# A change to a kernel

A Trainium2 kernel in raw Bass. Each change is traced through the code before it is run; then its result is given, and at the end why.

## The inputs

The reference program's inputs, by name, type and shape:

~~~text
x: float32 [4, 256, 128]
ctx_1024: float32 [4, 256, 128]
mask_1x1xSxS2_ik0: int32 [1, 1, 256, 256]
mask_BxS2_bk0: bool [4, 256]
L0_xattn_w_q: float32 [128, 128]
L0_xattn_b_q: float32 [128]
L0_xattn_w_k: float32 [128, 128]
L0_xattn_b_k: float32 [128]
L0_xattn_w_v: float32 [128, 128]
L0_xattn_b_v: float32 [128]
L0_xattn_w_o: float32 [128, 128]
L0_xattn_b_o: float32 [128]
L0_ffn_classifier_weight: float32 [40, 128]
L0_ffn_e_score_correction_bias: float32 [40]
L0_ffn_gate_up_proj: float32 [40, 128, 128]
L0_ffn_down_proj: float32 [32, 128, 64]
L1_xattn_Wq: float32 [128, 128]
L1_xattn_bq: float32 [128]
L1_xattn_Wk: float32 [128, 128]
L1_xattn_bk: float32 [128]
L1_xattn_Wo: float32 [128, 128]
L1_xattn_bo: float32 [128]
L1_ffn_scale: float32 [128]
L1_ffn_centroids: float32 [8, 128]
L1_ffn_up_w: float32 [8, 128, 512]
L1_ffn_down_w: float32 [8, 256, 128]
~~~

## The kernel

This version passes the check below. Parts that the changes do not touch are left out, as marked.

~~~python
import math
from contextlib import ExitStack
import numpy as np
import concourse.bass as bass
from concourse import mybir
F32 = mybir.dt.float32
F32R = mybir.dt.float32r
BF16 = mybir.dt.bfloat16
I32 = mybir.dt.int32
U8 = mybir.dt.uint8
ALU = mybir.AluOpType
ACT = mybir.ActivationFunctionType
AX = mybir.AxisListType
P = 128
B, S, D = 4, 256, 128
T = B * S
TILES = T // P
QT = S // P
H0, DK = 16, 8
PAIRS = H0 // 2
# ... lines 21 to 25 left out
UNITS = 16
CHUNK = UNITS * P
GROUPS, GT = 2, 512
MASKED = -float(2 ** 30)
# ... lines 30 to 84 left out
                  "oproj1": (4, 4, 3, 3), "norm3": (5, 4, 3, 4), "skip": (5, 5, 5, 5), "xb1": (5, 5, 5, 5), "xT4": (7, 7, 7, 7),
                  "dist": (8, 8, 8, 8), "rank": (11, 11, 9, 8), "rows": (11, 11, 11, 9), "xb2": (17, 17, 17, 17)},
                 {"xb0": (0, 0, 0, 0), "xb1": (1, 1, 1, 1), "xb2": (5, 5, 5, 5)})
# ... lines 88 to 94 stand in the diff
        for name, at in PREP.items():
            if b > 1 and s == PAIRS * (b - 2) + at:
                tasks.append((name, b))
        if s == PAIRS * (b + 1) - 1:
            tasks.insert(0, ("maxT", b))
        tasks += tail_tasks(s, b)
    return tasks
def tail_tasks(s, b):
    return [(name, b) for name, at in TAIL.items() if s == PAIRS * b + B_START + PAIRS + 1 + at]
# ... lines 104 to 119 left out
def build(nc, x, ctx_t, ctx_tok, mask_q, mask_k, pad, small, rows, experts, ident, rope, sort, fill, out):
    with ExitStack() as ctx:
        def sb(name, shape, dt=F32):
            return ctx.enter_context(nc.sbuf_tensor(name, shape, dt))
        def sem(name):
            return ctx.enter_context(nc.semaphore(name))
        psum = ctx.enter_context(nc.psum_tensor("psum", [P, 8, 512], F32))
        row_blocks = [nc.dram_tensor(f"row_blocks{g}", [BLOCKS * P, ROW], F32, kind="Internal").ap() for g in range(GROUPS)]
        route = nc.dram_tensor("route", [E_ROUTED, T], F32, kind="Internal").ap()
        qk_scratch = nc.dram_tensor("qk_scratch", [B, 2, 2, 2, DK * PAIRS, S], F32, kind="Internal").ap()
        x_in = sb("x_in", [P, TILES, D])
# ... lines 131 to 139 left out
        id32 = sb("id32", [P, P])
# ... lines 141 to 144 left out
        maskb = sb("maskb", [P, 2, QT, S], BF16)
        allmasked = sb("allmasked", [P, QT])
        iddiag = sb("iddiag", [P, QT, P])
        ones16 = iddiag[0:1, 0, 0:P // 2].bitcast(BF16)
        ones = sb("ones", [P, P])
        padneg = sb("padneg", [P, B, S], BF16)
        late = sb("late", [P, 4096])
        raw = late[:, 0:2048].rearrange("p (a n) -> p a n", a=2)
        ctxT = late[:, 3072:4096]
# ... lines 154 to 157 left out
        rot = early[:, 4096:6144].rearrange("p (n t i q) -> p n t i q", n=2, t=2, i=2)
        qk = sb("qk", [P, 2, S])
        parts = sb("parts", [P, 2048], F32R)
# ... lines 161 to 166 stand in the diff
        maxrow = sb("maxrow", [16, 2, S], F32R)
        pvT = sb("pvT", [P, QUADS, S])
        maskq_i = pvT[:, :, :].bitcast(I32).rearrange("p (m t) k -> p m t k", m=2)
        rden = sb("rden", [P, 2, H0])
        ctxn = sb("ctxn", [P, 2, QT, D])
        pad8 = ctxn[:, 0, :, :].rearrange("p t d -> p (t d)").bitcast(U8)
# ... lines 173 to 214 left out
        all16 = sb("all16", [P, P], BF16)
# ... lines 216 to 232 left out
        so_n, so_first, so_end = so[:, 248:256], so[:, 256:264], so[:, 264:272]
        so_expert = so[:, 276:276 + BLOCKS]
        in_x, in_x1, in_xrest, in_ctx0, in_ctx, in_qkw, in_small, in_ident, in_rope, in_ropek, in_mask, in_rows, in_pad, in_late = (
# ... lines 236 to 241 stand in the diff
        scratch_q = [sem(f"scratch_q{b}") for b in range(B)]
        stack_in = [sem(f"stack_in{b}") for b in range(B)]
        maxrow_in = [sem(f"maxrow_in{b}") for b in range(B)]
        out_done = sem("out_done")
        route_out = [sem(f"route_out{b}") for b in range(B)]
        wb_in = [sem(f"wb_in{i}") for i in range(WB_ROOMS)]
        in_sort, rows_out, out_rows = (sem(n) for n in ("in_sort", "rows_out", "out_rows"))
        filled = [sem(f"filled{g}") for g in range(GROUPS)]
        blocks_in = [[sem(f"blocks_in{g}{c}") for c in range(3)] for g in range(GROUPS)]
        place_ready, weight_ready, token_ready = (sem(n) for n in ("place_ready", "weight_ready", "token_ready"))
        blk_u, blk_h, blk_y, blk_xhi, blk_silu, blk_hid, blk_turned, blk_out = (
            sem(n) for n in ("blk_u", "blk_h", "blk_y", "blk_xhi", "blk_silu", "blk_hid", "blk_turned", "blk_out"))
        dve_self, pool_self = sem("dve_self"), sem("pool_self")
        misc_full, misc_dve, misc_act = sem("misc_full"), sem("misc_dve"), sem("misc_act")
        consts_ready, masks_ready, norm_stats, normed = (sem(n) for n in ("consts_ready", "masks_ready", "norm_stats", "normed"))
        maxes_read = sem("maxes_read")
        hidden_ready, up_read, nm1_ready, dve_consts, qk_ready, x4_ready = (
            sem(n) for n in ("hidden_ready", "up_read", "nm1_ready", "dve_consts", "qk_ready", "x4_ready"))
        csum_done, cls_ready = sem("csum_done"), sem("cls_ready")
        rw_ready, skip_normed, rms_ready, shift_ready = (
            sem(n) for n in ("rw_ready", "skip_normed", "rms_ready", "shift_ready"))
        rstd_ready, qks_ready, pool_consts, wsplit, acc4_ready = (
            sem(n) for n in ("rstd_ready", "qks_ready", "pool_consts", "wsplit", "acc4_ready"))
        exps_done, pv_evicted, act_exp_rt, silu_ready, y_evicted, whi_ready, xsq_done, xsc_ready, qhi_ready = (
            sem(n) for n in ("exps_done", "pv_evicted", "act_exp_rt", "silu_ready", "y_evicted",
                             "whi_ready", "xsq_done", "xsc_ready", "qhi_ready"))
        notfull_done, scores_max, scores_exp, pv_done, gates_done, ups_done, y_done = (
            sem(n) for n in ("notfull_done", "scores_max", "scores_exp", "pv_done", "gates_done", "ups_done", "y_done"))
        def gate_bank(n):
            return psum[:, (0, 1, 4)[n % 3], :]
        def small_w(name):
# ... lines 273 to 278 stand in the diff
            return 0 if t + B_START >= A_SLOTS and t % 2 == 1 else 2
        def a_bank(s):
# ... lines 281 to 285 left out
        for s in range(SLOTS):
            for name, b in slot_tasks(s):
                if name == "vproj" and 2 <= b + 1 < B:
                    LN_ORDER.append((0, b + 1))
                if name == "oproj":
                    LN_ORDER.append((1, b))
        for u in range(UNITS):
            for name, b in unit_tasks(u, 1):
                if name == "oproj":
                    LN_ORDER.append((1, b))
# ... lines 296 to 298 left out
        def _(sp):
            def x_batches(lo, hi, signal):
                sp.dma_start(x_in[:, QT * lo:QT * hi, :],
                             x[S * lo:S * hi, :].rearrange("(t p) d -> p t d", p=P)).then_inc(signal, 16)
            x_batches(0, 1, in_x)
            sp.dma_start(id32[:, :], ident).then_inc(in_ident, 16)
# ... lines 305 to 320 stand in the diff
                    for r in range(2):
                        sp.dma_start(qk_scratch[b, r, t].rearrange("l c q -> c l q"),
                                     qks[64 * r:64 * (r + 1), b % 2, t, :, :].bitcast(F32)).then_inc(written, 16)
                def rows_of(t, r, first):
                    return stacks[64 * r + first:64 * r + first + 16, t, b % 3, :, :].bitcast(F32).rearrange("c j q -> c (j q)")
                def read_both(t, r, first):
                    src = qk_scratch[b, r, t].rearrange("l (d j) q -> (l d) (j q)", j=PAIRS)
                    sp.dma_start(rows_of(t, r, first), src).then_inc(stack_in[b], 16)
                def read_turned(r):
                    src = qk_scratch[b, r, 0].rearrange("l (d j) q -> l d (j q)", j=PAIRS)
                    for half in range(2):
                        sp.dma_start(rows_of(0, r, 16)[8 * half:8 * (half + 1), :], src[1 - half]).then_inc(stack_in[b], 16)
                sp.wait_ge(qks_ready, 2 * b + 1)
                write(1, scratch_k[b])
                sp.wait_ge(scratch_k[b], 32)
                if b >= 3:
                    sp.wait_ge(scores_exp, PAIRS * (b - 2))
                read_both(1, 0, 0)
                sp.wait_ge(qks_ready, 2 * b + 2)
# ... lines 340 to 343 left out
                sp.wait_ge(scratch_q[b], 32)
# ... lines 345 to 347 left out
            def maxrow_batch(b):
                sp.wait_ge(misc_dve, misc_reads(("maxT", b)))
                for r in range(2):
                    sp.dma_start(stacks[64 * r + 32:64 * r + 33, 0, b % 3, :, :].bitcast(F32),
                                 maxrow[PAIRS * r:PAIRS * (r + 1), b % 2, :].bitcast(F32)).then_inc(maxrow_in[b], 16)
            def route_batch(b):
                sp.wait_ge(misc_act, misc_reads(("wT", b)))
# ... lines 355 to 361 stand in the diff
                    if name == "maxT":
                        maxrow_batch(b)
                    if name == "wT":
                        route_batch(b)
            sp.dma_start(sortc[:, :], sort).then_inc(in_sort, 16)
            for n in range(N_DENSE):
                g, u = n // UNITS, n % UNITS
                if u == 0:
                    for b in (2 * g, 2 * g + 1):
                        sp.wait_ge(route_out[b], 16)
                if n >= WB_ROOMS:
                    sp.wait_ge(up_read, n - WB_ROOMS + 1)
                for e in range(2):
                    sp.dma_start(wb[n % WB_ROOMS][64 * e:64 * (e + 1), :], route[2 * u + e:2 * u + e + 1, GT * g:GT * (g + 1)]
                                 .to_broadcast([64, GT])).then_inc(wb_in[n % WB_ROOMS], 16)
# ... lines 377 to 384 left out
            sp.wait_ge(y_done, N_DENSE)
            sp.dma_start(wdown[:, :], experts[:, 5, :]).then_inc(in_wdown1, 16)
            for g in range(GROUPS):
                sp.wait_ge(rows_out, 64 * (g + 1))
                blocks_of = row_blocks[g].rearrange("(j p) c -> p j c", p=P)
                sp.dma_start(row_blk[g][:, 0:4, 0:D], blocks_of[:, 0:4, 0:D]).then_inc(blocks_in[g][0], 16)
                sp.dma_start(row_blk[g][:, 4:BLOCKS, 0:D], blocks_of[:, 4:BLOCKS, 0:D]).then_inc(blocks_in[g][1], 16)
                sp.dma_start(row_blk[g][:, :, D:ROW], blocks_of[:, :, D:ROW]).then_inc(blocks_in[g][2], 16)
        @block.gpsimd
        def _(pool):
            own = [0]
            def then(ins):
                own[0] += 1
                ins.then_inc(pool_self, 1)
# ... lines 399 to 410 stand in the diff
                nc.gpsimd.tensor_tensor(rstd[:, at, :], veps[:, at, :], half[:, 0, :], ALU.pow).then_inc(rstd_ready, 1)
            def inv_sqrt_group(n):
                pool.wait_ge(norm_stats, n + 1)
                then(nc.gpsimd.tensor_scalar_add(veps[:, :, :], mv[:, :, :, 1], LN_EPS))
                nc.gpsimd.tensor_tensor(rstd[:, :, :], veps[:, :, :], half[:, :, :], ALU.pow).then_inc(rstd_ready, 1)
            def rms_factor(b):
                pool.wait_ge(norm_stats, ln_index(3, b) + 1)
                then(nc.gpsimd.tensor_scalar(rms[:, 0, :, :], mv[:, :, :, 1], 1.0 + RMS_EPS, LN_EPS * RMS_EPS, ALU.mult, ALU.add))
                nc.gpsimd.tensor_tensor(rms[:, 1, :, :], rms[:, 0, :, :], half[:, :, :], ALU.pow).then_inc(rms_ready, 1)
            def skip_shift(b):
                pool.wait_ge(rstd_ready, ln_index(3, b) + 1)
                then(nc.gpsimd.tensor_scalar(rms[:, 2, :, :], mv[:, :, :, 0], -1.0, None, ALU.mult))
                nc.gpsimd.tensor_tensor(rms[:, 2, :, :], rms[:, 2, :, :], rstd[:, :, :], ALU.mult).then_inc(shift_ready, 1)
            def split_qk(b, t):
                pool.wait_ge(qhi_ready, 2 * b + 2 - t)
                nc.gpsimd.tensor_tensor(qks[:, b % 2, t, 1, :], qk[:, t, :], qks[:, b % 2, t, 0, :].bitcast(F32),
                                        ALU.subtract).then_inc(qks_ready, 1)
            def split_weights(i):
                c, q = i // 4, i % 4
                pool.wait_ge(whi_ready, i + 1)
                ws = ws0[:, c, :, 512 * q:512 * (q + 1)] if c < 2 else we[:, :, 512 * (i - 8):512 * (i - 7)]
# ... lines 432 to 452 stand in the diff
                if name == "oproj":
                    inv_sqrt(ln_index(1, b), ln_index(1, b) % 2)
# ... lines 455 to 461 left out
                if name == "rank":
# ... lines 463 to 467 left out
                    nc.gpsimd.tensor_tensor(row_tok[:, :, D:2 * D], xres[:, :, :, :].rearrange("p a t d -> p (a t) d"),
                                            xn[:, :, :, :].rearrange("p a t d -> p (a t) d"), ALU.add).then_inc(acc4_ready, 1)
# ... lines 470 to 506 left out
        def _(act):
            def split_weights(i):
                c, q = i // 4, i % 4
                if q % 2 == 0:
                    act.wait_ge(in_raw[i // 2], 16)
                if q % 2 == 0 and 2 <= i < SPLITS - 2:
                    act.wait_ge(wsplit, i)
                    k = i // 2 + 1
                    nc.scalar.dma_start(raw[:, k % 2, :],
                                        experts[:, k // 2 if k < 4 else k // 2 + 1, 1024 * (k % 2):1024 * (k % 2 + 1)]
                                        ).then_inc(in_raw[k], 16)
                if i == 8:
                    act.wait_ge(scores_exp, A_SLOTS)
                ws = ws0[:, c, :, 512 * q:512 * (q + 1)] if c < 2 else we[:, :, 512 * (i - 8):512 * (i - 7)]
                src = raw[:, (i // 2) % 2, 512 * (q % 2):512 * (q % 2 + 1)]
                nc.scalar.copy(ws[:, 0, :], src).then_inc(whi_ready, 1)
            def evict(task, dst, src, bias=None):
                act.wait_ge(misc_full, misc_index(task) + 1)
                if bias is None:
                    nc.scalar.copy(dst, src).then_inc(misc_act, 1)
                else:
                    nc.scalar.activation(dst, src, ACT.Identity, bias=bias).then_inc(misc_act, 1)
            def misc_task(name, b):
                task = (name, b)
                m = misc_bank(task) if name in MISC_READER else None
                if name == "xT":
                    evict(task, xnT[:, b % 2, :], m[:, 0:S])
# ... lines 534 to 540 stand in the diff
                    evict(task, ctxnT[:, b % 2, :], m[:, 0:S])
                elif name == "xT2":
                    act.wait_ge(misc_full, misc_index(task) + 1)
                    nc.scalar.copy(xs[:, 0, S * b:S * (b + 1)], m[:, 0:S])
                    nc.scalar.copy(cls32[:, b % 2, :], m[:, 0:S]).then_inc(cls_ready, 1)
# ... lines 546 to 549 left out
                elif name == "logits":
                    act.wait_ge(misc_dve, misc_reads(task))
                    for t in range(QT):
                        last = nc.scalar.activation(rt_e[:, t, :], rt_s[:, t, :], ACT.Exp,
                                                    bias=rt_neg[:, t:t + 1], accum_out=rt_sum[:, t:t + 1])
# ... lines 555 to 561 left out
                elif name in ("s1", "s1_"):
                    k = int(name == "s1_")
                    act.wait_ge(nm1_ready, 2 * b + k + 1)
                    for t in range(QT):
                        last = nc.scalar.activation(sm1[b][k][:, t, :], m[:, S * t:S * (t + 1)], ACT.Exp,
                                                    bias=nm1[:, k, t:t + 1], accum_out=sum1[:, k, t:t + 1])
# ... lines 568 to 572 left out
                elif name == "dist":
                    act.wait_ge(shift_ready, b + 1)
                    for t in range(4):
                        last = nc.scalar.activation(xn[:, t // 2, t % 2, :], xres[:, t // 2, t % 2, :], ACT.Identity,
                                                    bias=rms[:, 2, t // 2, t % 2:t % 2 + 1], scale=rstd[:, t // 2, t % 2:t % 2 + 1])
# ... lines 578 to 587 left out
                elif name in ("xb0", "xb1", "xb2"):
                    c = int(name[-1])
                    n_cols = P * (min(4 * c + 4, BLOCKS) - 4 * c)
                    act.wait_ge(misc_full, misc_index(task) + 1)
# ... lines 592 to 597 stand in the diff
                    act.wait_ge(scores_exp, t + 1)
                    if t >= 4:
                        act.wait_ge(pv_done, (t - 4) // 2 + 1)
                    nc.scalar.activation(probs[:, t % 4, :, :, :],
                                         psum[:, b_bank(t):b_bank(t) + 2, :].rearrange("p r (k q) -> p r k q", k=QT),
                                         ACT.Exp).then_inc(exps_done, 1)
                if t >= 4 and t % 4 == 0:
# ... lines 605 to 624 stand in the diff
                nc.scalar.activation(gate_bank(n), gate_bank(n), ACT.Silu).then_inc(silu_ready, 1)
                if wi < SPLITS and n % 2 == 1:
                    split_weights(wi)
                    wi += 1
                if n == UNITS + DOWN_LAG - 1:
                    act.wait_ge(y_done, UNITS)
                    nc.scalar.copy(yT[:, :], psum[:, 5, :]).then_inc(y_evicted, 1)
                for late in range(2):
                    for name, b in unit_tasks(n, late):
                        misc_task(name, b)
            act.wait_ge(y_done, N_DENSE)
            act.wait_ge(misc_full, misc_index(("yT", 0)) + 1)
            nc.scalar.copy(yT[:, :], psum[:, 5, :]).then_inc(y_evicted, 1)
            act.wait_ge(hidden_ready, N_DENSE)
            for g in range(GROUPS):
                for i in range(BLOCKS + 2):
                    for name, b in block_tasks(g, "act", 3 * i):
                        misc_task(name, b)
                    if i < BLOCKS:
# ... lines 644 to 647 left out
                        nc.scalar.activation(sg[:, n % 2, 0:HID], psum[:, n % 2, 0:HID], ACT.Silu).then_inc(blk_silu, 1)
# ... lines 649 to 658 left out
        def _(dve):
            own = [0]
            def then(ins):
                own[0] += 1
                ins.then_inc(dve_self, 1)
                dve.wait_ge(dve_self, own[0])
            def norm_begin(at, src):
                for t in range(QT):
                    last = nc.vector.bn_stats(stats[:, at, t, :], src[:, t, :])
                then(last)
                for t in range(QT):
                    last = nc.vector.bn_aggr(mv[:, at, t, :], stats[:, at, t, :])
                last.then_inc(norm_stats, 1)
            def norm_begin_group(src):
                for t in range(4):
                    last = nc.vector.bn_stats(stats[:, t // 2, t % 2, :], src(t))
                then(last)
# ... lines 676 to 678 left out
            def norm_end(n, src):
                dve.wait_ge(rstd_ready, n + 1)
                for t in range(QT):
# ... lines 682 to 689 stand in the diff
            nc.vector.memset(d_nd[:, :, :], NEG)
            nc.vector.memset(d_rep[:, :, :], NEG).then_inc(dve_consts, 1)
            dve.wait_ge(in_x, 16)
            norm_begin(0, x_in[:, 0:QT, :])
            dve.wait_ge(in_ident, 16)
# ... lines 695 to 712 stand in the diff
                nc.vector.scalar_tensor_tensor(c2[:, 1, :], small_w("cent"), -1.0, small_w("cent"), ALU.mult, ALU.mult)
                nc.vector.memset(ones16, 1.0).then_inc(consts_ready, 1)
                dve.wait_ge(in_rows, 16)
                dve.wait_ge(in_pad, 16)
                then(nc.vector.tensor_scalar(padneg[:, :, :], pad8.rearrange("p (b k) -> p b k", b=B), NEG, None,
                                             ALU.mult))
            def misc_task(name, b):
# ... lines 720 to 725 left out
                if name in ("qproj", "kproj"):
                    t, names = (0, ("bq", "bqr")) if name == "qproj" else (1, ("bk", "bkr"))
                    nc.vector.scalar_tensor_tensor(rot[:, b % 2, t, 0, :], m[:, 0:S], small_w(names[0]),
                                                   ropet[:, 2 * t, :], ALU.add, ALU.mult)
                    nc.vector.scalar_tensor_tensor(rot[:, b % 2, t, 1, :], m[:, S:2 * S], small_w(names[1]),
                                                   ropet[:, 2 * t + 1, :], ALU.add,
                                                   ALU.mult).then_inc(misc_dve, 1)
                    dve.wait_ge(misc_dve, misc_reads(task))
                    if b >= 1:
                        dve.wait_ge(qks_ready, 2 * b - t)
                    last = nc.vector.tensor_tensor(qk[:, t, :], rot[:, b % 2, t, 0, :], rot[:, b % 2, t, 1, :], ALU.add)
                    if task == ("qproj", 0):
                        then(last)
                        dve.wait_ge(notfull_done, 1)
# ... lines 740 to 745 stand in the diff
                        last = nc.vector.tensor_tensor(
                            vheads[:, b % 3, k, :, 0:DK], m[:, D * k:D * (k + 1)].rearrange("p (h d) -> p h d", d=DK),
                            rowb[:, ROW_BV:ROW_BV + D].rearrange("p (h d) -> p h d", d=DK), ALU.add)
                    last.then_inc(misc_dve, 1)
                    if 2 <= b + 1 < B:
                        dve.wait_ge(in_xrest, 16)
                        norm_begin((b + 1) % 2, x_in[:, QT * (b + 1):QT * (b + 2), :])
# ... lines 753 to 755 left out
                elif name in ("ctx0", "ctx1"):
# ... lines 757 to 759 left out
                    nc.vector.tensor_tensor(ctxn[:, b % 2, t, :].rearrange("p (h d) -> p h d", d=DK), v[:, :, 0:DK],
                                            rden[:, t, :].unsqueeze(2).to_broadcast([P, H0, DK]),
                                            ALU.mult).then_inc(misc_dve, 1)
                elif name == "oproj":
                    then(nc.vector.tensor_tensor(x_in[:, 2 * b:2 * b + 2, :], x_in[:, 2 * b:2 * b + 2, :],
                                                 rowb[:, ROW_BO:ROW_BO + D].unsqueeze(1).to_broadcast([P, QT, D]), ALU.add))
                    nc.vector.tensor_tensor(xres[:, b % 2, :, :], x_in[:, 2 * b:2 * b + 2, :],
                                            m[:, 0:QT * D].rearrange("p (t d) -> p t d", t=QT), ALU.add).then_inc(misc_dve, 1)
# ... lines 768 to 797 left out
                elif name == "route2":
# ... lines 799 to 801 left out
                    nc.vector.tensor_scalar(rt_w[:, :, :], rt_w[:, :, :], ROUTE_SCALE, None, ALU.mult).then_inc(rw_ready, 1)
# ... lines 803 to 807 left out
                elif name == "yT":
                    nc.vector.tensor_tensor(acc[:, 4 * b:4 * b + 4, :], acc[:, 4 * b:4 * b + 4, :],
                                            m.rearrange("p (t d) -> p t d", t=4), ALU.add).then_inc(misc_dve, 1)
                    dve.wait_ge(misc_dve, misc_reads(task))
                    norm_begin_group(lambda t: acc[:, 4 * b + t, :])
                elif name == "norm2":
# ... lines 814 to 822 left out
                    dve.wait_ge(normed, 2 * B + b + 1)
                    nc.vector.tensor_tensor(acc[:, 4 * b:4 * b + 4, :], acc[:, 4 * b:4 * b + 4, :],
                                            rowb[:, ROW_BO1:ROW_BO1 + D].unsqueeze(1).to_broadcast([P, 4, D]),
                                            ALU.add).then_inc(dve_self, 1)
# ... lines 827 to 881 left out
                elif name == "rank":
# ... lines 883 to 890 left out
                    nc.vector.scalar_tensor_tensor(so_pos, so_first.unsqueeze(1).to_broadcast([P, 4, E1]), float(P), before,
                                                   ALU.mult, ALU.add).then_inc(misc_dve, 1)
# ... lines 893 to 895 left out
                    then(nc.vector.tensor_tensor(so_end, so_first, so_n, ALU.add))
                    then(nc.vector.tensor_tensor(so_le, so_end.unsqueeze(1).to_broadcast([P, BLOCKS, E1]),
                                                 sortc[:, SORT_BLOCK:SORT_BLOCK + BLOCKS * E1].rearrange("p (j e) -> p j e", e=E1),
                                                 ALU.is_le))
                    then(nc.vector.tensor_reduce(so_expert, so_le, AX.X, ALU.add))
                    nc.vector.tensor_scalar(weight_i[:, b, :], so_expert, float(E1 - 1), float(HID), ALU.min,
                                            ALU.mult).then_inc(weight_ready, 1)
            for s in range(SLOTS):
                if s < A_SLOTS:
                    b, j = s // PAIRS, s % PAIRS
# ... lines 906 to 925 stand in the diff
                                            psum[:, bank:bank + 2, :].rearrange("p r (t k) -> p r t k", t=QT), AX.X,
                                            ALU.max, negate=True).then_inc(maxes_read, 1)
                if s > 0:
                    for name, b in slot_tasks(s):
                        if name == "norm0":
                            norm_end(ln_index(0, b), x_in[:, QT * b:QT * (b + 1), :])
                        misc_task(name, b)
                if s == PAIRS:
                    late_consts()
                if s == PAIRS + 2:
                    dve.wait_ge(csum_done, 1)
                    then(nc.vector.tensor_copy(c2[:, 1, :], psum[:, BANK_NOTFULL, 0:E1]))
            for n in range(N_DENSE):
                dve.wait_ge(ups_done, n + 1)
                dve.wait_ge(wb_in[n % WB_ROOMS], 32 * (n // WB_ROOMS + 1))
                nc.vector.tensor_tensor(sg[:, n % 2, :], wb[n % WB_ROOMS], psum[:, 2 + n % 2, :],
                                        ALU.mult).then_inc(up_read, 1)
# ... lines 943 to 946 left out
                nc.vector.tensor_tensor(hid[:, n % HID_ROOMS, :], sg[:, n % 2, :], gate_bank(n),
                                        ALU.mult).then_inc(hidden_ready, 1)
# ... lines 949 to 952 left out
            for g in range(GROUPS):
                for i in range(BLOCKS + 2):
                    for name, b in block_tasks(g, "dve", 3 * i):
                        misc_task(name, b)
                    if i < BLOCKS:
# ... lines 958 to 961 left out
                        nc.vector.tensor_tensor(h32[:, n % 2, 0:HID], sg[:, n % 2, 0:HID], psum[:, n % 2, HID:2 * HID],
                                                ALU.mult).then_inc(blk_hid, 1)
# ... lines 964 to 970 left out
                    if i >= 2:
                        n, j = BLOCKS * g + i - 2, i - 2
                        dve.wait_ge(blk_y, n + 1)
                        nc.vector.tensor_tensor(row_blk[g][:, j, D:2 * D], row_blk[g][:, j, D:2 * D], psum[:, 5 - n % 2, 0:D],
                                                ALU.add).then_inc(blk_out, 1)
        @block.tensor
        def _(pe):
# ... lines 978 to 984 left out
            def mm(o, w, r, start=True, stop=True):
                return nc.tensor.matmul(o, w, r, start=start, stop=stop, skip_group_check=True)
# ... lines 987 to 990 left out
            def misc_task(name, b):
# ... lines 992 to 995 left out
                if name == "k1proj":
                    last = mm(m, small_w("wk1"), ctxT[:, GT * b:GT * (b + 1)])
                elif name == "xT":
                    k = ln_index(0, b)
                    if b == 0:
                        pe.wait_ge(in_ident, 16)
                    pe.wait_ge(normed, k + 1)
                    for t in range(QT):
                        last = nc.tensor.transpose(m[:, P * t:P * (t + 1)], xn[:, k % 2, t, :], id32[:, :])
                elif name == "qproj":
                    pe.wait_ge(misc_act, misc_reads(("xT", b)))
# ... lines 1007 to 1013 stand in the diff
                elif name == "vproj":
                    pe.wait_ge(in_small, 16)
                    for k in range(QT):
                        last = mm(m[:, D * k:D * (k + 1)], ctxT[:, S * b + P * k:S * b + P * (k + 1)], small_w("wv"))
                elif name == "maxT":
                    pe.wait_ge(maxes_read, PAIRS * (b + 1))
                    for t in range(QT):
                        last = nc.tensor.transpose(m[0:16, P * t:P * (t + 1)], negmax[:, b % 2, t, :], id32[:, :])
# ... lines 1022 to 1030 left out
                elif name == "oproj":
                    pe.wait_ge(misc_act, misc_reads(("ctxT", b)))
# ... lines 1033 to 1051 left out
                elif name == "xT3":
                    pe.wait_ge(normed, 2 * B + b + 1)
# ... lines 1054 to 1088 left out
                elif name in ("xb0", "xb1", "xb2"):
                    c = int(name[-1])
                    pe.wait_ge(blocks_in[b][min(c, 1)], 16)
                    for j in range(4 * c, min(4 * c + 4, BLOCKS)):
                        last = nc.tensor.transpose(m[:, P * (j - 4 * c):P * (j - 4 * c + 1)], row_blk[b][:, j, 0:D], id32[:, :])
                elif name == "rank":
                    pe.wait_ge(misc_dve, misc_reads(("dist", b)))
                    last = mm(m[:, 0:5 * E1], before16[:, :], oh16[:, :, :].rearrange("p t e -> p (t e)"), True, False)
                    for t in range(4):
                        last = mm(m[:, E1 * (t + 1):5 * E1], all16[:, :], oh16[:, t, :].unsqueeze(1).to_broadcast([P, 4 - t, E1]),
                                  False, t == 3)
                elif name == "dist":
                    pe.wait_ge(misc_act, misc_reads(("xT4", b)))
                    pe.wait_ge(consts_ready, 1)
# ... lines 1103 to 1116 stand in the diff
                a_b, a_j, b_b, b_j = s // PAIRS, s % PAIRS, t // PAIRS, t % PAIRS
                if has_a:
# ... lines 1119 to 1131 stand in the diff
                            last = mm(psum[:, bank + r, S * q:S * (q + 1)], stacks[rows_r, 0, a_b % 3, a_j, P * q:P * (q + 1)],
                                      stacks[rows_r, 1, a_b % 3, a_j, :], False, q == QT - 1)
# ... lines 1134 to 1139 stand in the diff
                    bank = b_bank(t)
                    reads = t if t >= 1 and b_bank(t - 1) == bank else t - 1
                    if reads >= 1:
                        pe.wait_ge(exps_done, reads)
                    for r in range(2):
                        mm(psum[:, bank + r, :], id16[:, :], maskb[:, 1, :, :].rearrange("p k q -> p (k q)"), True, False)
                    if b_j == 0:
                        pe.wait_ge(maxrow_in[b_b], 32)
                    for k in range(QT):
                        for r in range(2):
                            rows_r = slice(64 * r, 64 * r + 33)
# ... lines 1151 to 1153 left out
                if t >= 1 and t % 2 == 0:
# ... lines 1155 to 1157 left out
                    if quad % QUADS == 0:
                        pe.wait_ge(misc_dve, misc_reads(("vproj", pb)))
# ... lines 1160 to 1172 left out
                if s == PAIRS + 2:
                    pe.wait_ge(consts_ready, 1)
                    mm(psum[:, BANK_NOTFULL, 0:E1], ones[:, :], c2[:, 1, :]).then_inc(csum_done, 1)
            def down(n):
# ... lines 1177 to 1180 left out
                if n == 0:
                    pe.wait_ge(pv_evicted, 2 * B)
                    pe.wait_ge(in_wdown, 16)
                mm(psum[:, 5, :], wdown[:, P * u:P * (u + 1)], hid[:, n % HID_ROOMS, :], u == 0, u == UNITS - 1).then_inc(y_done, 1)
            for n in range(N_DENSE):
# ... lines 1186 to 1194 left out
                if n == 2:
                    pe.wait_ge(pv_evicted, 2 * B - 1)
# ... lines 1197 to 1215 left out
            def block_up(g, j, at):
# ... lines 1217 to 1228 left out
                mm(u, xl, wh, False, True).then_inc(blk_u, 1)
# ... lines 1230 to 1280 left out
    return np.tile(np.repeat(one, PAIRS, axis=0), (2, 1, 1)).astype(np.float32)
# ... lines 1282 to 1318 left out
        a(L1_ffn_down_w).reshape(E1, 2, P, D).transpose(2, 0, 1, 3).reshape(P, CHUNK)], axis=1)
# ... lines 1320 to 1333 left out
~~~

## The check

Each version is built for the chip and then run in the instruction-level simulator with its race detector on. The run must end, and the outputs must be finite and agree with the reference within bounds. A version can fail by a data race, a semaphore race, a deadlock, NaN or inf, wrong values, a read of memory that it has not written, or a refusal by the build. The simulator fills memory that was never written with NaN and refuses most reads of bytes that still belong to an earlier tile.

## Change 1, to the kernel above

~~~diff
--- before.py
+++ after.py
@@ -88,7 +88,11 @@
 def slot_tasks(s):
     tasks = []
     if s == 0:
-        return [("kproj", 0), ("xT", 0), ("qproj", 0), ("kproj", 1), ("xT", 1), ("qproj", 1), ("vproj", 0)]
+        return [("kproj", 0), ("xT", 0), ("qproj", 0), ("xT", 1)]
+    if s == 1:
+        return [("kproj", 1), ("qproj", 1)]
+    if s == 5:
+        tasks.append(("vproj", 0))
     if s == PAIRS - 1:
         tasks.append(("vproj", 1))
     for b in range(B):
@@ -161,6 +165,9 @@
         qks = parts[:, :].rearrange("p (n t l q) -> p n t l q", n=2, t=2, l=2)
         big = sb("big", [P, 6 * CHUNK], F32R)
         stacks = big[:, :].rearrange("p (t b j q) -> p t b j q", t=2, b=3, j=PAIRS)
+        picks = big[:, 2 * CHUNK:2 * CHUNK + 29 * 64].rearrange("p (w c) -> p w c", c=64)
+        pick_cols = picks.rearrange("p w (d j) -> p (w d) j", j=PAIRS)
+        one_row = sb("one_row", [P, 1])
         vaug = sb("vaug", [P, 3, QT, VW * H0 + 32 - VW])
         vheads = vaug[:, :, :, 0:VW * H0].rearrange("p b k (h c) -> p b k h c", c=VW)
         negmax = sb("negmax", [P, 2, QT, 16])
@@ -236,6 +243,9 @@
             sem(n) for n in ("in_x", "in_x1", "in_xrest", "in_ctx0", "in_ctx", "in_qkw", "in_small", "in_ident", "in_rope", "in_ropek",
                              "in_mask", "in_rows", "in_pad", "in_late"))
         ones_rows = sem("ones_rows")
+        in_ctx1, in_maskk, warm_ready, picks_ready, notfull_read, heads_done, heads_act, heads_dve = (
+            sem(n) for n in ("in_ctx1", "in_maskk", "warm_ready", "picks_ready", "notfull_read", "heads_done", "heads_act",
+                             "heads_dve"))
         in_raw = [sem(f"in_raw{i}") for i in range(SPLITS // 2)]
         in_wdown, in_wdown1 = sem("in_wdown"), sem("in_wdown1")
         scratch_k = [sem(f"scratch_k{b}") for b in range(B)]
@@ -273,6 +283,9 @@
             return sm[:, SM[name][0]:SM[name][1]]
         def misc_bank(task):
             return psum[:, 6 + misc_index(task) % 2, :]
+        K_BANK, Q_BANK = (0, 1, 2, 3), (4, 2, 3, 5)
+        def head_pairs(t, k):
+            return stacks[0:104, t, 0, 2 * k:2 * k + 2, :], psum[0:104, (Q_BANK, K_BANK)[t][k], :].rearrange("p (j q) -> p j q", j=2)
         BANK_PV = 4
         BANK_NOTFULL = 5
         def b_bank(t):
@@ -305,16 +318,17 @@
             sp.dma_start(sm[:, 0:SMALL_QK], small[:, 0:SMALL_QK]).then_inc(in_qkw, 16)
             sp.dma_start(ctxT[:, 0:S], ctx_t[:, 0:S]).then_inc(in_ctx0, 16)
             sp.dma_start(ropet[:, 2:4, :], rope[:, 2:4, :]).then_inc(in_ropek, 16)
+            x_batches(1, 2, in_x1)
             sp.dma_start(maskq_i[:, 0, :, :], mask_q).then_inc(in_mask, 16)
-            sp.dma_start(maskq_i[:, 1, :, :], mask_k).then_inc(in_mask, 16)
             sp.dma_start(ropet[:, 0:2, :], rope[:, 0:2, :]).then_inc(in_rope, 16)
-            x_batches(1, 2, in_x1)
-            sp.dma_start(ctxT[:, S:T], ctx_t[:, S:T]).then_inc(in_ctx, 16)
+            sp.dma_start(ctxT[:, S:2 * S], ctx_t[:, S:2 * S]).then_inc(in_ctx1, 16)
+            sp.dma_start(maskq_i[:, 1, :, :], mask_k).then_inc(in_maskk, 16)
             sp.dma_start(sm[:, SMALL_QK:SMALL], small[:, SMALL_QK:SMALL]).then_inc(in_small, 16)
             sp.dma_start(rowb[:, :], rows.to_broadcast([P, ROWS])).then_inc(in_rows, 16)
+            x_batches(2, B, in_xrest)
+            sp.dma_start(ctxT[:, 2 * S:T], ctx_t[:, 2 * S:T]).then_inc(in_ctx, 16)
+            sp.dma_start(pad8, pad.to_broadcast([P, T])).then_inc(in_pad, 16)
             def late_loads():
-                x_batches(2, B, in_xrest)
-                sp.dma_start(pad8, pad.to_broadcast([P, T])).then_inc(in_pad, 16)
                 sp.dma_start(ctxk[:, :, :], ctx_tok.rearrange("(t p) d -> p t d", p=P)).then_inc(in_late, 16)
             def stack_batch(b):
                 def write(t, written):
@@ -355,7 +369,7 @@
                 sp.dma_start(route[:, S * b:S * (b + 1)], wT[0:E_ROUTED, b % 2, :]).then_inc(route_out[b], 16)
             for s in range(SLOTS):
                 for name, b in slot_tasks(s):
-                    if name == "kproj":
+                    if name == "kproj" and b > 0:
                         stack_batch(b)
                         if b == 1:
                             late_loads()
@@ -399,12 +413,12 @@
                 pool.wait_ge(pool_self, own[0])
             nc.gpsimd.memset(half[:, :, :], -0.5)
             nc.gpsimd.memset(ones[:, :], 1.0).then_inc(pool_consts, 1)
+            nc.gpsimd.memset(picks.bitcast(F32), 0.0).then_inc(picks_ready, 1)
             pool.wait_ge(pool_consts, 1)
             def ones_beside_keys(buffer):
                 for r in range(2):
                     nc.gpsimd.memset(stacks[64 * r + 32:64 * r + 33, 1, buffer, :, :].bitcast(F32), 1.0).then_inc(ones_rows, 1)
-                pool.wait_ge(ones_rows, 2 * (buffer + 1))
-            ones_beside_keys(0)
+                pool.wait_ge(ones_rows, 2 * buffer)
             def inv_sqrt(n, at):
                 pool.wait_ge(norm_stats, n + 1)
                 then(nc.gpsimd.tensor_scalar_add(veps[:, at, :], mv[:, at, :, 1], LN_EPS))
@@ -432,21 +446,19 @@
                 src = raw[:, (i // 2) % 2, 512 * (q % 2):512 * (q % 2 + 1)]
                 nc.gpsimd.tensor_tensor(ws[:, 1, :], src, ws[:, 0, :].bitcast(F32), ALU.subtract).then_inc(wsplit, 1)
             inv_sqrt(0, 0)
+            inv_sqrt(1, 1)
             wi = 0
             for s in range(SLOTS):
-                if s in (1, 2):
-                    pool.wait_ge(qks_ready, 4)
-                    ones_beside_keys(s)
+                if s in (2, 3):
+                    ones_beside_keys(s - 1)
                 for name, b in slot_tasks(s):
                     if name in ("qproj", "kproj"):
                         split_qk(b, int(name == "kproj"))
-                    if (name, b) == ("qproj", 0):
-                        inv_sqrt(1, 1)
                     if name == "vproj" and 2 <= b + 1 < B:
                         inv_sqrt(ln_index(0, b + 1), ln_index(0, b + 1) % 2)
                     if name == "oproj":
                         inv_sqrt(ln_index(1, b), ln_index(1, b) % 2)
-                if s % 3 == 2 and s > 2 and wi < 8:
+                if s % 3 == 2 and s > PAIRS and wi < 8:
                     split_weights(wi)
                     wi += 1
             def late_task(name, b):
@@ -534,7 +546,9 @@
                 elif name in ("qproj", "kproj"):
                     t = int(name == "kproj")
                     act.wait_ge(qk_ready, 2 * b + 2 - t)
-                    if b >= 2:
+                    if b == 2:
+                        act.wait_ge(heads_done, 4 if t else 8)
+                    elif b > 2:
                         act.wait_ge((scratch_k if t else scratch_q)[b - 2], 32)
                     nc.scalar.copy(qks[:, b % 2, t, 0, :], qk[:, t, :]).then_inc(qhi_ready, 1)
                 elif name == "ctxT":
@@ -592,6 +606,14 @@
                     if b == 1:
                         act.wait_ge(blk_u, BLOCKS)
                     nc.scalar.copy(xbT[c][:, 0, 0:n_cols], m[:, 0:n_cols]).then_inc(blk_xhi, 1)
+            def heads_evict(t, k, done, bias=0.0):
+                act.wait_ge(heads_done, done)
+                dst, src = head_pairs(t, k)
+                if t:
+                    ins = nc.scalar.activation(dst, src, ACT.Identity, bias=bias)
+                else:
+                    ins = nc.scalar.copy(dst, src)
+                ins.then_inc(heads_act, 1)
             for s in range(SLOTS):
                 t = s - B_START
                 if 0 <= t < A_SLOTS:
@@ -605,20 +627,38 @@
                     c = t // 4 - 1
                     act.wait_ge(pv_done, 2 * (c + 1))
                     if c == 0:
-                        act.wait_ge(masks_ready, 1)
+                        act.wait_ge(masks_ready, 2)
                     elif c % 2 == 0:
                         act.wait_ge(misc_full, misc_index(("ctx1", c // 2 - 1)) + 1)
                     nc.scalar.copy(pvT[:, 2 * (c % 2):2 * (c % 2) + 2, :],
                                    psum[:, BANK_PV + c % 2, :].rearrange("p (a q) -> p a q", a=2)).then_inc(pv_evicted, 1)
-                for name, b in sorted(slot_tasks(s), key=lambda task: (s == 0 and task[1], task[0] != "xT")):
-                    misc_task(name, b)
-                if s == 2:
+                if s == 0:
+                    act.wait_ge(picks_ready, 1)
+                    act.wait_ge(in_ident, 16)
+                    for r in range(2):
+                        rows_r = slice(64 * r, 64 * r + 64)
+                        for blocks in (slice(2 + 8 * r, 4 + 8 * r), slice(16 + 8 * r, 19 + 8 * r, 2)):
+                            nc.scalar.copy(picks[rows_r, blocks, :], id32[rows_r, rows_r].unsqueeze(1).to_broadcast([64, 2, 64])
+                                           ).then_inc(picks_ready, 1)
+                    for name in ("xT", "kproj", "qproj"):
+                        misc_task(name, 0)
+                    act.wait_ge(dve_consts, 1)
+                    heads_evict(1, 0, 1, one_row[0:104, 0:1])
+                    heads_evict(1, 2, 3, one_row[0:104, 0:1])
+                    misc_task("xT", 1)
+                    for k in (0, 1, 2, 3):
+                        heads_evict(0, k, 5 + k)
+                else:
+                    for name, b in sorted(slot_tasks(s), key=lambda task: task[0] != "xT"):
+                        misc_task(name, b)
+                if s == PAIRS + 1:
+                    act.wait_ge(scores_max, PAIRS + 1)
                     for k in range(2):
                         nc.scalar.dma_start(raw[:, k, :], experts[:, 0, 1024 * k:1024 * (k + 1)]).then_inc(in_raw[k], 16)
                 if s == 3 * PAIRS + 2:
                     nc.scalar.dma_start(wdown[:, :], experts[:, 2, :]).then_inc(in_wdown, 16)
-                if s % 3 == 2 and 1 <= s // 3 <= 8:
-                    split_weights(s // 3 - 1)
+                if s % 3 == 2 and 3 <= s // 3 <= 10:
+                    split_weights(s // 3 - 3)
             wi = 8
             for n in range(N_DENSE):
                 act.wait_ge(gates_done, n + 1)
@@ -682,8 +722,10 @@
                     last = nc.vector.tensor_scalar(xn[:, n % 2, t, :], src[:, t, :], mv[:, n % 2, t, 0:1],
                                                    rstd[:, n % 2, t:t + 1], ALU.subtract, ALU.mult)
                 last.then_inc(normed, 1)
-            nc.vector.memset(vaug[:, :, :, :], 1.0)
-            nc.vector.memset(all16[:, :], 1.0)
+            nc.vector.memset(all16[:, :], 1.0).then_inc(warm_ready, 1)
+            nc.vector.memset(one_row[:, :], 0.0)
+            for r in range(2):
+                nc.vector.memset(one_row[64 * r + 32:64 * r + 33, :], 1.0)
             nc.vector.memset(oh16[:, 4, :], 0.0)
             nc.vector.memset(rt_sel[:, :, :], NEG)
             nc.vector.memset(rt_rep[:, :, :], NEG)
@@ -695,18 +737,24 @@
             nc.vector.tensor_copy(id16[:, :], id32[:, :])
             norm_end(0, x_in[:, 0:QT, :])
             dve.wait_ge(dve_consts, 1)
+            nc.vector.memset(vaug[:, :, :, :], 1.0)
             def masks():
-                dve.wait_ge(in_mask, 32)
-                then(nc.vector.tensor_scalar(maskb[:, :, :, :], maskq_i[:, :, :, :], 0.0, MASKED, ALU.is_equal, ALU.mult))
+                dve.wait_ge(in_mask, 16)
+                then(nc.vector.tensor_scalar(maskb[:, 0, :, :], maskq_i[:, 0, :, :], 0.0, MASKED, ALU.is_equal, ALU.mult))
                 then(nc.vector.tensor_reduce(allmasked[:, :], maskb[:, 0, :, :], AX.X, ALU.max))
                 then(nc.vector.tensor_scalar(allmasked[:, :], allmasked[:, :], -1.0, None, ALU.is_gt))
                 for t in range(QT):
                     last = nc.vector.tensor_scalar(iddiag[:, t, :], id32[:, :], allmasked[:, t:t + 1], None, ALU.mult)
                 last.then_inc(masks_ready, 1)
+            def key_masks():
+                dve.wait_ge(in_maskk, 16)
+                nc.vector.tensor_scalar(maskb[:, 1, :, :], maskq_i[:, 1, :, :], 0.0, MASKED, ALU.is_equal,
+                                        ALU.mult).then_inc(masks_ready, 1)
             def zero_masked():
                 for t in range(2):
                     last = nc.vector.tensor_tensor(ropet[:, t, :], ropet[:, t, :], psum[:, BANK_NOTFULL, 0:S], ALU.mult)
-                then(last)
+                last.then_inc(notfull_read, 1)
+                dve.wait_ge(notfull_read, 1)
             def late_consts():
                 dve.wait_ge(in_small, 16)
                 nc.vector.tensor_scalar(c2[:, 0, :], small_w("cent"), 2.0, None, ALU.mult)
@@ -740,6 +788,8 @@
                         last = nc.vector.tensor_tensor(qk[:, t, :], qk[:, t, :], psum[:, BANK_NOTFULL, 0:S], ALU.mult)
                     last.then_inc(qk_ready, 1)
                 elif name == "vproj":
+                    if b == 0:
+                        dve.wait_ge(in_rows, 16)
                     if b >= 3:
                         dve.wait_ge(pv_done, QUADS * (b - 2))
                     for k in range(QT):
@@ -906,20 +956,22 @@
                     if s == 0:
                         for task in slot_tasks(0):
                             if task == ("kproj", 0):
+                                dve.wait_ge(in_x1, 16)
+                                norm_begin(1, x_in[:, QT:2 * QT, :])
                                 dve.wait_ge(in_qkw, 16)
                                 dve.wait_ge(in_ropek, 16)
                             if task == ("qproj", 0):
                                 masks()
                                 dve.wait_ge(in_rope, 16)
-                            if task == ("kproj", 1):
-                                zero_masked()
-                                dve.wait_ge(in_x1, 16)
-                                norm_begin(1, x_in[:, QT:2 * QT, :])
                             if task == ("xT", 1):
                                 norm_end(1, x_in[:, QT:2 * QT, :])
-                            if task == ("vproj", 0):
-                                dve.wait_ge(in_rows, 16)
+                                zero_masked()
                             misc_task(*task)
+                        for k in (1, 3):
+                            dve.wait_ge(heads_done, k + 1)
+                            dst, src = head_pairs(1, k)
+                            nc.vector.tensor_scalar(dst, src, one_row[0:104, 0:1], None, ALU.add).then_inc(heads_dve, 1)
+                        key_masks()
                     dve.wait_ge(scores_max, s + 1)
                     bank = a_bank(s)
                     nc.vector.tensor_reduce(negmax[:, b % 2, :, :].rearrange("p t (r j) -> p r t j", r=2)[:, :, :, j],
@@ -1007,7 +1059,7 @@
                     mm(m[:, 0:S], small_w("wq"), xnT[:, b % 2, :])
                     last = mm(m[:, S:2 * S], small_w("wqr"), xnT[:, b % 2, :])
                 elif name == "kproj":
-                    pe.wait_ge(in_ctx0 if b == 0 else in_ctx, 16)
+                    pe.wait_ge((in_ctx0, in_ctx1, in_ctx, in_ctx)[b], 16)
                     pe.wait_ge(in_qkw, 16)
                     mm(m[:, 0:S], small_w("wk"), ctxT[:, S * b:S * (b + 1)])
                     last = mm(m[:, S:2 * S], small_w("wkr"), ctxT[:, S * b:S * (b + 1)])
@@ -1103,14 +1155,42 @@
                     for t in range(4):
                         last = mm(m[:, E1 * t:E1 * (t + 1)], cls32[:, t // 2, P * (t % 2):P * (t % 2 + 1)], c2[:, 0, :])
                 last.then_inc(misc_full, 1)
-            for task in slot_tasks(0):
+            def keep_warm(products):
+                for _ in range(products):
+                    mm(psum[:, BANK_PV, :], all16[:, :], all16[:, :].unsqueeze(1).to_broadcast([P, 4, P]))
+            def heads_apart(t, k):
+                bank = (Q_BANK, K_BANK)[t][k]
+                for j in (2 * k, 2 * k + 1):
+                    for l in range(2):
+                        first = 8 * (2 * (1 - l) if t else 16 - l)
+                        last = mm(psum[0:104, bank, S * (j % 2):S * (j % 2 + 1)], pick_cols[:, first:first + 104, j],
+                                  qks[:, 0, t, l, :], l == 0, l == 1)
+                last.then_inc(heads_done, 1)
+            pe.wait_ge(warm_ready, 1)
+            keep_warm(8)
+            for task in slot_tasks(0)[0:3]:
                 misc_task(*task)
-                if task == ("qproj", 0):
-                    pe.wait_ge(masks_ready, 1)
-                    pe.wait_ge(pool_consts, 1)
-                    for t in range(QT):
-                        last = mm(psum[:, BANK_NOTFULL, P * t:P * (t + 1)], ones[:, :], iddiag[:, t, :])
-                    last.then_inc(notfull_done, 1)
+                if task == ("xT", 0):
+                    keep_warm(2)
+            keep_warm(3)
+            pe.wait_ge(masks_ready, 1)
+            pe.wait_ge(pool_consts, 1)
+            for t in range(QT):
+                last = mm(psum[:, BANK_NOTFULL, P * t:P * (t + 1)], ones[:, :], iddiag[:, t, :])
+            last.then_inc(notfull_done, 1)
+            pe.wait_ge(picks_ready, 5)
+            pe.wait_ge(qks_ready, 1)
+            for k in range(4):
+                heads_apart(1, k)
+            misc_task("xT", 1)
+            pe.wait_ge(qks_ready, 2)
+            heads_apart(0, 0)
+            pe.wait_ge(heads_act, 2)
+            heads_apart(0, 1)
+            pe.wait_ge(heads_dve, 2)
+            heads_apart(0, 2)
+            pe.wait_ge(notfull_read, 1)
+            heads_apart(0, 3)
             for s in range(SLOTS):
                 t = s - B_START
                 has_a, has_b = s < A_SLOTS, 0 <= t < A_SLOTS
@@ -1119,13 +1199,15 @@
                     reads = s if s >= 1 and a_bank(s) == a_bank(s - 1) else s - 1
                     if reads >= 1:
                         pe.wait_ge(maxes_read, reads)
+                    if s in (0, 1, 6):
+                        pe.wait_ge(heads_act, {0: 3, 1: 5, 6: 6}[s])
                     bank = a_bank(s)
                     for r in range(2):
                         mm(psum[:, bank + r, :], id16[:, :], maskb[:, 0, :, :].rearrange("p t k -> p (t k)"), True, False)
-                    if a_j == 0:
+                    if a_j == 0 and a_b > 0:
                         pe.wait_ge(stack_in[a_b], 160)
                         if a_b < 3:
-                            pe.wait_ge(ones_rows, 2 * (a_b + 1))
+                            pe.wait_ge(ones_rows, 2 * a_b)
                     for q in range(QT):
                         for r in range(2):
                             rows_r = slice(64 * r, 64 * r + 32)
@@ -1134,6 +1216,7 @@
                     last.then_inc(scores_max, 1)
                 if has_b:
                     if t == 0:
+                        pe.wait_ge(masks_ready, 2)
                         pe.wait_ge(maxes_read, B_START)
                     if s == A_SLOTS:
                         pe.wait_ge(maxes_read, A_SLOTS)
~~~

### Trace

1. The hunks, in order.
 - `slot_tasks`: slot 0 keeps kproj0, xT0, qproj0, xT1; kproj1 and qproj1 go to slot 1, vproj0 to slot 5.
 - Views `picks` and `pick_cols` in `big`; new tensor `one_row`.
 - Eight semaphores.
 - `K_BANK`, `Q_BANK`, `head_pairs`.
 - SP: load order, split masks and context, earlier xrest and pad, no `stack_batch(0)`.
 - Pool: memset of `picks`, ones rows only for buffers 1 and 2, `inv_sqrt(1, 1)` earlier, weight splits later.
 - ACT: batch-2 wait on `heads_done`, `heads_evict`, slot-0 order, `masks_ready` 2, later raw loads.
 - DVE: `one_row`, moved `vaug` memset, `key_masks`, `notfull_read`, two key evictions.
 - PE: context semaphores chosen by batch, `keep_warm`, `heads_apart`, new waits in slots 0, 1, 6 and 11, no `stack_in[0]`.

2. Where is `picks`? CHUNK is 2048, so it covers columns 4096 to 5951 of `big`. In `stacks`, t has stride 6144 and b has stride 2048, so this is t=0, b=2. The new head writes go to b=0, columns 0 to 2047 and 6144 to 8191: no overlap. The batch-2 queries land on `picks` by DMA after `qks_ready` reaches 6. That needs ACT's query copy, which follows `act.wait_ge(heads_done, 4 if t else 8)`. All eight `heads_apart` calls, and so all reads of `picks`, are then done. The ones rows are t=1. Closed.

3. Are the selected rows right? ACT fills blocks 2, 3, 16, 18 from partitions 0-63 and 10, 11, 24, 26 from 64-127. For keys, `first` is 16 for l=0 (blocks 2-14) and 0 for l=1 (blocks 0-12). So hi falls on rows 0-15 and 64-79, lo on 16-31 and 80-95: hi, hi, lo, lo in groups of 8. For queries, `first` is 128 (blocks 16-28) and 120 (blocks 15-27). Blocks 16 and 18 give hi at rows 0 and 16, lo at 8 and 24; blocks 24 and 26 give hi at 64 and 80, lo at 72 and 88. The order is hi, lo, hi, lo. All four products arise once each, as with the DMA layout of `read_both` plus `read_turned`. The last index is 128+104 = 232 = 29*8, inside the view. Column (d, j) picks partition 64r+8d+j, which matches `(d j)` in the DMA path.

4. Row 32, used by the second pass's `slice(64 * r, 64 * r + 33)`: key rows 32 and 96 get zero from `picks` plus `one_row`, hence 1.0. Query rows 32 and 96 get zero, then `maxrow_batch(0)`. Can ACT's query copy land after that DMA? maxT waits for `maxes_read` 8, which needs slot 6, which waits for `heads_act` 6, all of ACT's evictions. Ordered. Batch 3 reuses buffer 0; the stack DMA that is printed writes 16-row bands at its `first`, and the unseen calls are not guessed at. The ones row is meant to remain.

5. `one_row` is zeroed, then overwritten at partitions 32 and 96 with no wait between. Is that write-after-write a race? Both are on DVE, whose queue the Trainium skill calls strict FIFO, and it describes a drain after each op. The skill's stale case is a read after a write. Also, a changed output quadrant holds the second instruction until earlier ones finish. The order of writes stands. Readers wait on `dve_consts`, incremented by a later DVE memset; DVE itself waits on it too. A small doubt remains over the detector's own view.

6. PSUM. Keys use banks 0-3, queries 4, 2, 3, 5.
 - Query 1 in bank 2: `pe.wait_ge(heads_act, 2)` covers ACT's K0 and K2.
 - Query 2 in bank 3: `heads_dve` 2 covers DVE's K1 and K3.
 - Query 3 in bank 5: `notfull_read` 1 follows DVE's last NOTFULL read in `zero_masked`; the qproj0 read is earlier in the same queue.
 - Query 0 in bank 4 follows only `keep_warm`, on the same engine and never read.
 
 Slot 0 waits for `heads_act` 3 (K0, K2, Q0) and has passed `heads_dve` 2, so banks 0 and 1 are free and j=0 is present. Slot 1 waits for 5, freeing banks 2 and 3. Is slot 0 on banks 0 and 1? The body of `a_bank` is left out; the waits agree with 0, then 2. Slots 2-3 need K1 and Q1 (4), slots 4-5 K2 and Q2 (5), slots 6-7 K3 and Q3 (6): all met. csum in bank 5 at slot 10 follows `heads_act` 6.

7. Accumulation: in each bank, group j even ends (l=1) before group j odd starts. A start clears bits of the whole bank but not data, so the finished half keeps its values.

8. Deadlock by hand, slot 0.
 - Pool: memsets, `inv_sqrt(0,0)`, `inv_sqrt(1,1)` needing `norm_stats` 2, then split K0 and Q0.
 - DVE: norm 0, norm 1's statistics (needs in_x1 only), kproj0, `masks`, qproj0, norm_end 1, `zero_masked`, evictions.
 - PE: kproj0, xT0, qproj0, NOTFULL, then heads.
 
 qproj0 on DVE waits `notfull_done`, which PE issues after `masks_ready` 1, set before that wait. K heads need `picks_ready` 5 = 1+4 and `qks_ready` 1: ACT fills `picks` first, before xT0. ACT then waits `qk_ready` 2, heads 1, heads 3, then xT1. PE does xT1 after the K heads with `normed` 2, set by DVE before its evictions. Nothing in PE before `heads_act` 2 needs ACT later than K2. No cycle.

9. Slot 1: PE does kproj1 under `in_ctx1`. ACT raises `qhi_ready` to 3 and 4, and Pool raises `qks_ready` to 3 and 4, in order. SP's `stack_batch(1)` feeds slot 8. Pool's ones at s=2, 3 follow its own splits, so the removed `qks_ready` 4 wait is subsumed. `ones_rows` values 2 and 4 match `2 * a_b`. The early return at s=1 would drop any PREP entry at offset 1; PREP is left out. norm0, xT and qproj of batch 2 cannot be that early, since their statistics begin with vproj1 in slot 7.

10. Masks: `in_mask` is now one DMA (16), `in_maskk` another. The key mask raises `masks_ready` to 2; the second pass and the first write of `pvT`, which overlays `maskq_i`, both wait for 2. `pad8` overlays `ctxn`, read in `late_consts` at slot 8 under `in_pad`; the ctx tasks write `ctxn` on the same engine. vproj0 waits for `in_rows`. The moved `vaug` memset precedes many DVE self-waits before slot 5.

11. `qks` buffer 0 is next written for batch 2, after `heads_done`; batch 3 still waits on `scratch_k[1]` and `scratch_q[1]`. No DMA reads batch 0's `qks` now, so no lost wait there.

12. Weight splits: ACT at s=11, 14, ..., 32; Pool at the same slots, eight each. ACT's wait for `wsplit` i refers to an earlier Pool slot. Raw loads at slot 9 wait for `scores_max` 9 from PE's slot 8. Moving later cannot expose an earlier reader of these buffers.

13. Legality: the F32R `picks` are memset through an F32 bitcast, ACT writes F32R, and PE reads both operands as F32R, M=104, N=256. Pool touches no PSUM. The DVE evictions have one PSUM tensor and a `[104, 1]` scalar. `one_row` adds 4 bytes.

14. No certain fault was found. The riskiest access is Q3's write into bank 5 after DVE's NOTFULL reads, closed by `pe.wait_ge(notfull_read, 1)`. The residual doubts are the unseen `a_bank` and PREP and the unfenced `one_row` writes. The forecast is a pass.

Verdict before the run: it passes the check (chance of passing: 82 in 100).

### Result

The version failed with a data race.

~~~text
RaceCondition: Single-core race (core 0)
WRITE(one_row) without proper synchronization with prior op WRITE(one_row) which is DVE instruction #2, but this WRITE is only synchronized with DVE instructions through #0.
Prior Instruction I-1025 : DVE Memset out=[dt.float32@one_row_set:[[1, 128], [1, 1]]] mode=Const constant=0 
Current Instruction I-1026 : DVE Memset out=[dt.float32@one_row_set+32:[[1, 1], [1, 1]]] mode=Const constant=1065353216 
~~~

## Trying a fix

The message names two DVE memsets of `one_row`. The prior one, DVE instruction #2, writes 0 to all 128 partitions; I-1026 writes 1.0 (bits 1065353216) at partition 32 and has synchronized only through #0. The change added both: `nc.vector.memset(one_row[:, :], 0.0)`, then a loop over partitions 32 and 96, with no wait between them. Step 5 raised the pair but relied on queue order, a drain and the quadrant hold; the check requires the first write's completion to be waited for. Partition 96 has the same overlap. A repair can signal the zeroing memset and wait before the loop. The DVE helper `then` does both, and one call there covers both later writes, which are disjoint. Another new overwrite, of `picks`, already has ACT waiting on `picks_ready`.

~~~diff
--- before.py
+++ after.py
@@ -724,5 +724,5 @@
                 last.then_inc(normed, 1)
             nc.vector.memset(all16[:, :], 1.0).then_inc(warm_ready, 1)
-            nc.vector.memset(one_row[:, :], 0.0)
+            then(nc.vector.memset(one_row[:, :], 0.0))
             for r in range(2):
                 nc.vector.memset(one_row[64 * r + 32:64 * r + 33, :], 1.0)
~~~

`then` raises `dve_self`, counts it in `own` and waits, so both writes of 1.0 follow the finished zeroing. Readers remain behind `dve_consts`, raised by a later DVE memset. The wait depends on nothing outside DVE, so it adds no deadlock, and later `then` calls use the same count. The main risk is a second fault that this early stop hid, in the head copies, the moved loads or the left-out `a_bank` and `PREP`. The printed waits there look complete. Chance of passing: 82 in 100.

The patched version failed with a data race.

~~~text
RaceCondition: Serialization hazard (Pool instruction with Q7 core 2 writing SBUF partitions 32-47 then Pool instruction with Q7 core 0 writing SBUF partitions 32-47): the earlier instruction is Pool instruction #16 and engine Pool is only synchronized with Pool instructions through #14 when the current instruction issues; two Q7 cores both reading, or both writing, the same 16 SBUF partitions at the same time can corrupt data and hang the Pool engine (seen on trn2 hardware). Make the Pool engine wait for the earlier instruction's completion before it issues the current one.
Earlier instruction:
I-294 :  PL TensorTensor wait:S[qhi_ready]>=4 out=[dt.float32r@parts_set+1280:[[2048, 128], [1, 256]]] in=[dt.float32@qk_set:[[512, 128], [1, 256]], dt.float32@parts_set+1024:[[2048, 128], [1, 256]]] op=AluOpType.subtract  update:S[qks_ready]++1
Current instruction:
[cut]
~~~

### A second try, on top of the first

The `one_row` race is gone; this fault lay behind it. I-294 is the Pool subtract of `split_qk(1, 0)`: it waits for `qhi_ready` 4 and raises `qks_ready`. The text of the current instruction is cut, but a Q7 core 0 writing partitions 32-47 fits the memset of `ones_beside_keys(1)`, which starts at partition 32. The subtract starts at 0, so its core 2 writes that band. The change puts both splits of batch 1 in slot 1 and the memset in slot 2, and drops `pool.wait_ge(qks_ready, 4)`. Step 9 called that wait subsumed by order, but Pool order does not hold one core behind another. The fourth `qks_ready` increment marks the subtract's completion, so the wait must return before the ones rows. `ones_beside_keys(2)` already follows the wait for `ones_rows` 2.

~~~diff
--- before.py
+++ after.py
@@ -451,4 +451,5 @@
             for s in range(SLOTS):
                 if s in (2, 3):
+                    pool.wait_ge(qks_ready, 4)
                     ones_beside_keys(s - 1)
                 for name, b in slot_tasks(s):
~~~

All four increments come from Pool's own splits in slots 0 and 1, issued before slot 2, so the wait can neither deadlock nor pass early. It completes both batch-1 splits before the memset at partition 32. In slot 3 it already holds. The wait inside `ones_beside_keys` guards what follows, and the printed early memsets start at partition 0. What remains is a third hidden fault, in the PE head products, PSUM reuse or left-out lines. Chance of passing: 80 in 100.

The patched version passed the check.

The run confirms that the two waits together satisfy the check; neither was run alone in a passing version, and the patched version was not run on a chip. Both add real completion order, so the patch cures the faults and keeps the change's design. It gives up the overlap of the ones rows in slot 2 with the batch-1 splits; in slot 3 the restored wait already holds. The printed lines show no further place to mend.

## Why change 1 failed

For two overlapping writes on DVE the check wants a wait or an explicit drain between them, not queue order: that queue order is not enough comes from the first message. No earlier line protected `one_row`, because the change introduced it.

The first run stopped before a second fault, which the next run showed. Its rule is that two Q7 cores must not both write, or both read, the same 16 partitions at the same time. Cores are counted from the operand's start partition, so a full-height Pool instruction and one starting at partition 32 give the same band to different cores, even when the bytes differ. The Trainium skill says that consecutive Pool instructions are no barrier between those cores. Before the change, `pool.wait_ge(qks_ready, 4)` protected these lines.

On a chip the two faults differ. In the Trainium skill's VectorE model, an output that starts in another quadrant than the last output into SBUF holds the instruction until every earlier Vector instruction has finished; here the quadrants run 0, 1, 3, so `one_row` is probably unharmed. The Pool hazard is real on trn2: it can corrupt data and hang the engine.

The trace in hindsight. Step 5 found the DVE pair and asked the right question, then closed it wrongly with "The order of writes stands". It answered for the chip and left the detector as "a small doubt". The printed code shows the discipline in `then`, which wraps `maskb[:, 0, :, :]` ahead of the dependent reduce and the first `x_in` add in `oproj`. Both guard a read after a write, so they show that queue order alone is not trusted there; for a write after a write it is the message that settles it.

Step 9 called the removed `qks_ready` 4 wait "subsumed" because the ones rows follow Pool's own splits. Issue after a split is not its completion. Searching for shared bytes would not have found this fault, since `qks` and `stacks` are different tensors. The question to ask was which core serves partitions 32-47 in each instruction: core 2 for the subtract that starts at 0, core 0 for the memset that starts at 32. The patched version restores the wait.

Step 14 listed the `one_row` doubt last, though the first run failed on it, and did not list the removed wait at all. It called Q3's write into bank 5 the riskiest access, which no run reported, and its forecast of a pass was wrong.

To carry over. When a change makes two DVE writes overlap, as by setting a buffer whole and then overwriting part of it, look for a semaphore increment and wait, or an explicit drain, between the two writes. When it drops a wait between two Pool instructions, compare their start partitions: different starts can put two Q7 cores on the same 16 partitions, even in different tensors, and queue order does not keep them apart.
